# A change to a kernel

A Trainium2 kernel in raw Bass. Each change is traced through the code before it is run; then its result is given, and at the end why.

## The inputs

From the reference program:

~~~python
kernel_name = 'mk_dlrm_tower_d1_rec_r8_d7e81d'
~~~

The reference program's inputs, by name, type and shape:

~~~text
dense_ctx: float32 [512, 16]
ids: int32 [512, 32]
tbl_0: float32 [1000, 256]
tbl_1: float32 [1000, 256]
tbl_2: float32 [1250, 256]
tbl_3: float32 [12500, 256]
tbl_4: float32 [1000, 256]
tbl_5: float32 [1000, 256]
tbl_6: float32 [1000, 256]
tbl_7: float32 [1000, 256]
tbl_8: float32 [1250, 256]
tbl_9: float32 [1250, 256]
tbl_10: float32 [12500, 256]
tbl_11: float32 [1250, 256]
tbl_12: float32 [1000, 256]
tbl_13: float32 [1000, 256]
tbl_14: float32 [12500, 256]
tbl_15: float32 [12500, 256]
tbl_16: float32 [1000, 256]
tbl_17: float32 [12500, 256]
tbl_18: float32 [12500, 256]
tbl_19: float32 [1000, 256]
tbl_20: float32 [1250, 256]
tbl_21: float32 [12500, 256]
tbl_22: float32 [1250, 256]
tbl_23: float32 [12500, 256]
tbl_24: float32 [1250, 256]
tbl_25: float32 [1000, 256]
tbl_26: float32 [1000, 256]
tbl_27: float32 [1250, 256]
tbl_28: float32 [1250, 256]
tbl_29: float32 [1000, 256]
tbl_30: float32 [1250, 256]
tbl_31: float32 [1250, 256]
W_top1: float32 [512, 512]
b_top1: float32 [512]
W_top2: float32 [512, 256]
b_top2: float32 [256]
W_top3: float32 [256, 1]
~~~

## The kernel

This version passes the check below.

~~~python
from contextlib import ExitStack
import concourse.bass as bass
from concourse import mybir
F32 = mybir.dt.float32
F32R = mybir.dt.float32r
I32 = mybir.dt.int32
ALU = mybir.AluOpType
ACT = mybir.ActivationFunctionType
P = 128
QUAD = 32
def table_bases(rows):
    bases, at = [], 0
    for r in rows:
        bases.append(at)
        at += r
    return bases
def dlrm_tower(nc, ids, row_base, tables, dense_t, identity, w1_pairs, w1_dense, b1, w2, b2, w3, out):
    BATCH, F = ids.shape
    D = tables.shape[1]
    H1 = w1_pairs.shape[2]
    H2 = w2.shape[1]
    ND = dense_t.shape[0]
    SPT = P // F
    TILES = BATCH // SPT
    TPU, TPQ, TPC = 2, 4, P // SPT
    UPC, QPC = TPC // TPU, TPC // TPQ
    CHUNKS = TILES // TPC
    KD = D // P
    JJ = F // (P // QUAD)
    N1, N2 = H1 // P, H2 // P
    SPLIT_TILES = 4 * TPQ
    LAG = TPU + 1
    IDX_GROUP = TPQ
    EARLY_QUADS = 6
    L1_STEP, L2_STEP, L3_STEP = 6, 23, 27
    L1_PACE = 5
    L1_MATMULS = N1 * (JJ + 1)
    MOVE_UNIT = 2 * EARLY_QUADS + 1
    H1_UNIT, H2_UNIT, Y_UNIT = L2_STEP // TPU - 1, L3_STEP // TPU - 1, L3_STEP // TPU
    FILLERS = 16
    BLOCKS, ACT_BLOCKS = 16, 6
    MOVES = 3
    assert D == 2 * P and F == QUAD and H1 == 4 * P and TILES == P and L1_STEP + 2 * L1_MATMULS // L1_PACE < L2_STEP
    with ExitStack() as ctx:
        def sb(name, shape, dt=F32):
            return ctx.enter_context(nc.sbuf_tensor(name, shape, dt))
        def psum(name, shape):
            return ctx.enter_context(nc.psum_tensor(name, shape, F32))
        def sem(name):
            return ctx.enter_context(nc.semaphore(name))
        ids_sb = sb("ids_sb", [TILES, P], I32)
        ids_first = sb("ids_first", [P, IDX_GROUP], I32)
        ids_f = sb("ids_f", [TILES, P])
        base_sb = sb("base_sb", [P, 1])
        idx = sb("idx", [P, TILES + TPC], I32)
        idx_now = sb("idx_now", [P, TPC], I32)
        ident = sb("ident", [P, P])
        rows = sb("rows", [P, TPC, D])
        hi_lo = sb("hi_lo", [P, SPLIT_TILES * KD, 2, P], F32R)
        hi_hi = sb("hi_hi", [P, 2, TPQ, P])
        sums = sb("sums", [P, TPC, P])
        pairs = sb("pairs", [P, JJ, P])
        w1_sb = sb("w1_sb", [P, JJ, H1])
        w1d_sb = sb("w1d_sb", [ND, H1])
        dense_sb = sb("dense_sb", [ND, BATCH])
        b1_sb = sb("b1_sb", [P, N1])
        w2_sb = sb("w2_sb", [P, N1, H2])
        b2_sb = sb("b2_sb", [P, N2])
        w3_sb = sb("w3_sb", [P, N2])
        h1 = sb("h1", [P, N1, P])
        h2 = sb("h2", [P, N2, P])
        y = sb("y", [1, BATCH])
        turned = psum("turned", [P, 2, TPU * KD, P])
        gram = psum("gram", [P, 2, TPQ, 2, P])
        p1 = psum("p1", [P, N1, P])
        p2 = psum("p2", [P, 4, P])
        ids_in = sem("ids_in")
        ids_first_in = sem("ids_first_in")
        base_in = sem("base_in")
        ident_in = sem("ident_in")
        weights_in = sem("weights_in")
        ids_float = sem("ids_float")
        ids_turned = sem("ids_turned")
        idx_made = sem("idx_made")
        idx_ready = sem("idx_ready")
        row_in = [sem(f"row_in{s}") for s in range(TPC)]
        units_turned = sem("units_turned")
        units_rounded = sem("units_rounded")
        units_split = sem("units_split")
        quads_multiplied = sem("quads_multiplied")
        quads_copied = sem("quads_copied")
        quads_summed = sem("quads_summed")
        moved_act = sem("moved_act")
        moved_dve = sem("moved_dve")
        p1_done = sem("p1_done")
        h1_ready = sem("h1_ready")
        p2_done = sem("p2_done")
        h2_ready = sem("h2_ready")
        p3_done = sem("p3_done")
        y_ready = sem("y_ready")
        out_done = sem("out_done")
        SPLIT_START, SUM_START, MUL_START = 2, 2, SPLIT_TILES // TPQ
        WEIGHT_DMAS = 7
        block = ctx.enter_context(nc.Block())
        def move_pairs(copy, part, blocks):
            t0, t1 = ((0, EARLY_QUADS * TPQ), (EARLY_QUADS * TPQ, TPC))[part // 2]
            half = len(blocks) // 2
            blocks = (blocks[:half], blocks[half:], blocks)[part]
            for m in blocks:
                g, q = m // (P // QUAD), m % (P // QUAD)
                src = sums[QUAD * g:QUAD * (g + 1), t0:t1, QUAD * g + JJ * q:QUAD * g + JJ * (q + 1)]
                dst = pairs[QUAD * q:QUAD * (q + 1), :, SPT * t0 + g:SPT * t1:SPT].rearrange("p j t -> p t j")
                last = copy(dst, src)
            return last
        def split_part(u, which):
            at = (u * TPU % SPLIT_TILES) * KD
            return hi_lo[:, at:at + TPU * KD, which, :]
        def last_p1(n):
            return gram[:, n // 2, n % 2 * TPU, 0, :]
        def last_p2(n):
            return (p1, p2)[n][:, 0, :]
        last_p3 = turned[0:1, 0, 0, :]
        @block.sync
        def _(sp):
            with nc.allow_non_contiguous_dma(reason="4 tiles' ids, so that the first gathers can start"):
                sp.dma_start(ids_first[:, :], ids[0:IDX_GROUP * SPT, :].rearrange("(t b) f -> (b f) t", b=SPT)
                             ).then_inc(ids_first_in, 16)
            sp.dma_start(ids_sb[:, :], ids.rearrange("(t b) f -> t (b f)", b=SPT)).then_inc(ids_in, 16)
            sp.dma_start(w1_sb[:, :, :], w1_pairs).then_inc(weights_in, 16)
            sp.dma_start(w2_sb[:, :, :], w2.rearrange("(k p) n -> p k n", p=P)).then_inc(weights_in, 16)
            sp.wait_ge(y_ready, 1 + CHUNKS)
            sp.dma_start(out, y[:, :]).then_inc(out_done, 16)
            sp.wait_ge(out_done, 16)
        @block.gpsimd
        def _(pool):
            with pool.Fori(0, CHUNKS) as c:
                for s in range(TPC):
                    if s % IDX_GROUP == 0:
                        pool.wait_ge(idx_ready, c * (TPC // IDX_GROUP) + s // IDX_GROUP + 1)
                        nc.gpsimd.nop(nofuse=True)
                    pool.indirect_dma_start(rows[:, s, :], None, tables,
                                            bass.IndirectOffsetOnAxis(idx_now[:, s:s + 1], 0)).then_inc(row_in[s], 16)
        @block.tensor
        def _(pe):
            def turn(c, t):
                unit = c * UPC + t // TPU
                if t % TPU == 0:
                    pe.wait_ge(units_split, unit + 1)
                pe.wait_ge(row_in[t], c * 16 + 16)
                for kd in range(KD):
                    last = nc.tensor.transpose(turned[:, t // TPU % 2, t % TPU * KD + kd, :],
                                               rows[:, t, kd * P:(kd + 1) * P], ident[:, :])
                if t % TPU == TPU - 1:
                    last.then_inc(units_turned, 1)
            def multiply(c, t):
                if t % TPU == 0:
                    pe.wait_ge(units_split, c * UPC + (SPLIT_START + t // TPU + 1))
                if t % TPQ == 0:
                    pe.wait_ge(quads_summed, c * QPC + t // TPQ + 1)
                for kd in range(KD):
                    at = (t % SPLIT_TILES) * KD + kd
                    last = nc.tensor.matmul(gram[:, t // TPQ % 2, t % TPQ, :, :].rearrange("p a b -> p (a b)"),
                                            hi_lo[:, at, 0, :], hi_lo[:, at, :, :].rearrange("p a b -> p (a b)"),
                                            start=(kd == 0), stop=(kd == KD - 1))
                if t % TPQ == TPQ - 1:
                    last.then_inc(quads_multiplied, 1)
            def first_layer(c, m0, m1):
                for m in range(m0, min(m1, L1_MATMULS)):
                    if m == 0:
                        pe.wait_ge(weights_in, 16 * WEIGHT_DMAS)
                        pe.wait_ge(moved_act, c * MOVES + MOVES)
                        pe.wait_ge(moved_dve, c * MOVES + MOVES)
                    n, k = m // (JJ + 1), m % (JJ + 1)
                    cols = slice(n * P, (n + 1) * P)
                    if k == 0:
                        nc.tensor.matmul(p1[:, n, :], w1d_sb[:, cols], dense_sb[:, bass.ds(c * P, P)],
                                         start=True, stop=False)
                        continue
                    last = nc.tensor.matmul(p1[:, n, :], w1_sb[:, k - 1, cols], pairs[:, k - 1, :],
                                            start=False, stop=(k == JJ))
                    if m == L1_MATMULS - 1:
                        last.then_inc(p1_done, 1)
            def second_layer(c, n):
                if n == 0:
                    pe.wait_ge(h1_ready, c + 1)
                    pe.wait_ge(y_ready, c + 1)
                for k in range(N1):
                    last = nc.tensor.matmul(p2[:, n, :], w2_sb[:, k, n * P:(n + 1) * P], h1[:, k, :],
                                            start=(k == 0), stop=(k == N1 - 1))
                if n == N2 - 1:
                    last.then_inc(p2_done, 1)
            def third_layer(c):
                pe.wait_ge(h2_ready, c + 1)
                for k in range(N2):
                    last = nc.tensor.matmul(p2[0:1, 2, :], w3_sb[:, k:k + 1], h2[:, k, :],
                                            start=(k == 0), stop=(k == N2 - 1))
                last.then_inc(p3_done, 1)
            def chunk(c, first):
                for t in range(TPC):
                    turn(c, t)
                    if t >= LAG:
                        multiply(c, t - LAG)
                    elif not first:
                        multiply(c - 1, t - LAG + TPC)
                    if not first and t >= L1_STEP:
                        first_layer(c - 1, (t - L1_STEP) * L1_PACE // 2, (t - L1_STEP + 1) * L1_PACE // 2)
                    if not first and L2_STEP <= t < L2_STEP + N2:
                        second_layer(c - 1, t - L2_STEP)
                    if not first and t == L3_STEP:
                        third_layer(c - 1)
            nc.tensor.sem_inc(quads_multiplied, MUL_START)
            nc.tensor.sem_inc(p1_done, 1)
            pe.wait_ge(ident_in, 16)
            pe.wait_ge(ids_float, 1)
            nc.tensor.transpose(p2[:, 3, :], ids_f[:, :], ident[:, :]).then_inc(ids_turned, 1)
            chunk(0, True)
            with pe.Fori(1, CHUNKS) as c:
                chunk(c, False)
            c = CHUNKS - 1
            for t in range(TPC - LAG, TPC):
                multiply(c, t)
            for _ in range(FILLERS):
                nc.tensor.matmul(turned[:, 0, 0:2, :].rearrange("p a b -> p (a b)"), hi_lo[:, 0, 0, :],
                                 hi_lo[:, 0, :, :].rearrange("p a b -> p (a b)"), start=True, stop=True)
            pe.wait_ge(moved_act, c * MOVES + MOVES)
            pe.wait_ge(moved_dve, c * MOVES + MOVES)
            for n in range(N1):
                cols = slice(n * P, (n + 1) * P)
                nc.tensor.matmul(last_p1(n), w1d_sb[:, cols], dense_sb[:, c * P:(c + 1) * P], start=True, stop=False)
                for k in range(JJ):
                    last = nc.tensor.matmul(last_p1(n), w1_sb[:, k, cols], pairs[:, k, :],
                                            start=False, stop=(k == JJ - 1))
                last.then_inc(p1_done, 1)
            pe.wait_ge(y_ready, c + 1)
            for k in range(N1):
                pe.wait_ge(h1_ready, c + k + 1)
                for n in range(N2):
                    last = nc.tensor.matmul(last_p2(n), w2_sb[:, k, n * P:(n + 1) * P], h1[:, k, :],
                                            start=(k == 0), stop=(k == N1 - 1))
                    if k == N1 - 1:
                        last.then_inc(p2_done, 1)
            for k in range(N2):
                pe.wait_ge(h2_ready, c + k + 1)
                last = nc.tensor.matmul(last_p3, w3_sb[:, k:k + 1], h2[:, k, :], start=(k == 0), stop=(k == N2 - 1))
            last.then_inc(p3_done, 1)
        @block.scalar
        def _(act):
            def copy(dst, src):
                return nc.scalar.activation(dst, src, ACT.Copy)
            def round_unit(c, u):
                if u % 2 == 0:
                    act.wait_ge(quads_multiplied, c * QPC + u // 2 + 1)
                act.wait_ge(units_turned, c * UPC + u + 1)
                copy(split_part(u, 0), turned[:, u % 2, :, :]).then_inc(units_rounded, 1)
            def copy_quad(c, q):
                act.wait_ge(quads_summed, c * QPC + q + 1)
                act.wait_ge(quads_multiplied, c * QPC + (MUL_START + q + 1))
                copy(hi_hi[:, q % 2, :, :], gram[:, q % 2, :, 0, :]).then_inc(quads_copied, 1)
            def move(c, part):
                if part == 0:
                    act.wait_ge(p1_done, c + 1)
                act.wait_ge(quads_summed, c * QPC + (SUM_START + (EARLY_QUADS, QPC)[part // 2]))
                move_pairs(copy, part, range(0, ACT_BLOCKS)).then_inc(moved_act, 1)
            def finish_h1(c):
                act.wait_ge(weights_in, 16 * WEIGHT_DMAS)
                act.wait_ge(p1_done, c + 2)
                for n in range(N1):
                    last = nc.scalar.activation(h1[:, n, :], p1[:, n, :], ACT.Relu, bias=b1_sb[:, n:n + 1])
                last.then_inc(h1_ready, 1)
            def chunk(c, first):
                for u in range(UPC):
                    if u % 2 == 1 and u >= 3:
                        copy_quad(c, (u - 3) // 2)
                    if u == 1 and not first:
                        copy_quad(c - 1, QPC - 1)
                    round_unit(c, u)
                    if u == 1 and not first:
                        move(c - 1, 2)
                    if u == H1_UNIT and not first:
                        finish_h1(c - 1)
                    if MOVE_UNIT <= u < MOVE_UNIT + 2:
                        move(c, u - MOVE_UNIT)
            act.dma_start(base_sb[:, :], row_base).then_inc(base_in, 16)
            act.dma_start(ident[:, :], identity).then_inc(ident_in, 16)
            act.dma_start(dense_sb[:, :], dense_t).then_inc(weights_in, 16)
            act.dma_start(w1d_sb[:, :], w1_dense).then_inc(weights_in, 16)
            act.dma_start(b1_sb[:, :], b1).then_inc(weights_in, 16)
            act.dma_start(b2_sb[:, :], b2).then_inc(weights_in, 16)
            act.dma_start(w3_sb[:, :], w3).then_inc(weights_in, 16)
            chunk(0, True)
            with act.Fori(1, CHUNKS) as c:
                chunk(c, False)
            copy_quad(CHUNKS - 1, QPC - 1)
            move(CHUNKS - 1, 2)
        @block.vector
        def _(dve):
            def split_unit(c, u):
                dve.wait_ge(units_rounded, c * UPC + u + 1)
                nc.vector.tensor_tensor(split_part(u, 1), turned[:, u % 2, :, :], split_part(u, 0).bitcast(F32),
                                        ALU.subtract).then_inc(units_split, 1)
            def renew_idx(c, g):
                nc.vector.tensor_copy(idx_now[:, g * IDX_GROUP:(g + 1) * IDX_GROUP],
                                      idx[:, bass.ds(c * TPC + (TPC + g * IDX_GROUP), IDX_GROUP)]
                                      ).then_inc(idx_ready, 1)
            def sum_quad(c, q, first):
                if not first and q == 0:
                    dve.wait_ge(moved_act, c * MOVES - 1)
                if not first and q == EARLY_QUADS:
                    dve.wait_ge(moved_act, c * MOVES)
                dve.wait_ge(quads_copied, c * QPC + q + 1)
                nc.vector.scalar_tensor_tensor(out=sums[:, q * TPQ:(q + 1) * TPQ, :], in0=hi_hi[:, q % 2, :, :],
                                               scalar=0.5, in1=gram[:, q % 2, :, 1, :], op0=ALU.mult,
                                               op1=ALU.add).then_inc(quads_summed, 1)
            def move(c, part):
                if part == 0:
                    dve.wait_ge(p1_done, c + 1)
                dve.wait_ge(quads_summed, c * QPC + (SUM_START + (EARLY_QUADS, QPC)[part // 2]))
                move_pairs(nc.vector.tensor_copy, part, range(ACT_BLOCKS, BLOCKS)).then_inc(moved_dve, 1)
            def finish_h2(c):
                dve.wait_ge(weights_in, 16 * WEIGHT_DMAS)
                dve.wait_ge(p2_done, c + 1)
                for n in range(N2):
                    last = nc.vector.tensor_scalar(h2[:, n, :], p2[:, n, :], b2_sb[:, n:n + 1], 0.0, ALU.add, ALU.max)
                last.then_inc(h2_ready, 1)
            def finish_y(c):
                dve.wait_ge(p3_done, c + 1)
                nc.vector.tensor_copy(y[:, bass.ds(c * P, P)], p2[0:1, 2, :]).then_inc(y_ready, 1)
            def chunk(c, first):
                for u in range(UPC):
                    if u % 2 == 1 and u >= 3:
                        sum_quad(c, (u - 3) // 2, first)
                    if u == 1 and not first:
                        sum_quad(c - 1, QPC - 1, False)
                    split_unit(c, u)
                    if (u + 1) * TPU % IDX_GROUP == 0:
                        renew_idx(c, (u + 1) * TPU // IDX_GROUP - 1)
                    if u == 1 and not first:
                        move(c - 1, 2)
                    if u == H2_UNIT and not first:
                        finish_h2(c - 1)
                    if MOVE_UNIT <= u < MOVE_UNIT + 2:
                        move(c, u - MOVE_UNIT)
                    if u == Y_UNIT and not first:
                        finish_y(c - 1)
            nc.vector.sem_inc(units_split, SPLIT_START)
            nc.vector.sem_inc(quads_summed, SUM_START)
            nc.vector.sem_inc(y_ready, 1)
            nc.vector.memset(idx[:, TILES:], 0)
            dve.wait_ge(base_in, 16)
            dve.wait_ge(ids_first_in, 16)
            nc.vector.tensor_scalar(idx_now[:, 0:IDX_GROUP], ids_first[:, :], base_sb[:, 0:1], None,
                                    ALU.add).then_inc(idx_ready, 1)
            dve.wait_ge(ids_in, 16)
            nc.vector.tensor_copy(ids_f[:, :], ids_sb[:, :]).then_inc(ids_float, 1)
            dve.wait_ge(ids_turned, 1)
            nc.vector.tensor_scalar(idx[:, 0:TILES], p2[:, 3, :], base_sb[:, 0:1], None, ALU.add).then_inc(idx_made, 1)
            dve.wait_ge(idx_made, 1)
            nc.vector.tensor_copy(idx_now[:, IDX_GROUP:], idx[:, IDX_GROUP:TPC]
                                  ).then_inc(idx_ready, TPC // IDX_GROUP - 1)
            chunk(0, True)
            with dve.Fori(1, CHUNKS) as c:
                chunk(c, False)
            sum_quad(CHUNKS - 1, QPC - 1, False)
            move(CHUNKS - 1, 2)
            c = CHUNKS - 1
            for n in range(N1):
                dve.wait_ge(p1_done, c + n + 2)
                nc.vector.tensor_scalar(h1[:, n, :], last_p1(n), b1_sb[:, n:n + 1], 0.0, ALU.add,
                                        ALU.max).then_inc(h1_ready, 1)
            for n in range(N2):
                dve.wait_ge(p2_done, c + n + 1)
                nc.vector.tensor_scalar(h2[:, n, :], last_p2(n), b2_sb[:, n:n + 1], 0.0, ALU.add,
                                        ALU.max).then_inc(h2_ready, 1)
            dve.wait_ge(p3_done, c + 1)
            nc.vector.tensor_copy(y[:, c * P:], last_p3).then_inc(y_ready, 1)
def kernel(**inputs):
    import numpy as np
    import concourse.bacc as bacc
    from concourse.bass_utils import run_bass_kernel_spmd
    ids = np.asarray(inputs["ids"])
    fields = ids.shape[1]
    tables = [np.asarray(inputs[f"tbl_{f}"]) for f in range(fields)]
    w1, w2, w3 = (np.asarray(inputs[f"W_top{n}"]) for n in (1, 2, 3))
    n_pairs = fields * (fields - 1) // 2
    row_base = np.tile(np.array(table_bases([len(t) for t in tables]), np.float32), P // fields)[:, None]
    i, j = np.indices((fields, fields))
    a, b = np.minimum(i, j), np.maximum(i, j)
    row = np.where(i == j, n_pairs, a * fields - a * (a + 1) // 2 + b - a - 1)
    padded = np.concatenate([w1[:n_pairs], np.zeros((1, w1.shape[1]), w1.dtype)])
    order = row.reshape(fields, P // QUAD, -1).transpose(1, 0, 2).reshape(P, -1)
    arrays = {
        "ids": ids,
        "row_base": row_base,
        "tables": np.concatenate(tables),
        "dense_t": np.ascontiguousarray(np.asarray(inputs["dense_ctx"]).T),
        "identity": np.eye(P, dtype=np.float32),
        "w1_pairs": padded[order],
        "w1_dense": w1[n_pairs:],
        "b1": np.ascontiguousarray(np.asarray(inputs["b_top1"]).reshape(-1, P).T),
        "w2": w2,
        "b2": np.ascontiguousarray(np.asarray(inputs["b_top2"]).reshape(-1, P).T),
        "w3": np.ascontiguousarray(w3[:, 0].reshape(-1, P).T),
    }
    nc = bacc.Bacc("TRN2", target_bir_lowering=False, num_devices=1)
    args = [nc.dram_tensor(name, a.shape, mybir.dt.from_np(a.dtype), kind="ExternalInput").ap()
            for name, a in arrays.items()]
    out = nc.dram_tensor("out", (1, ids.shape[0]), F32, kind="ExternalOutput").ap()
    dlrm_tower(nc, *args, out)
    result = run_bass_kernel_spmd(nc, [arrays], core_ids=[0]).results[0]["out"]
    return result.reshape(-1, 1)
~~~

## The check

Each version is built for the chip and then run in the instruction-level simulator with its race detector on. The run must end, and the outputs must be finite and agree with the reference within bounds. A version can fail by a data race, a semaphore race, a deadlock, NaN or inf, wrong values, a read of memory that it has not written, or a refusal by the build. The simulator fills memory that was never written with NaN and refuses most reads of bytes that still belong to an earlier tile.

## Change 1, to the kernel above

~~~diff
--- before.py
+++ after.py
@@ -14,33 +14,45 @@
         bases.append(at)
         at += r
     return bases
-def dlrm_tower(nc, ids, row_base, tables, dense_t, identity, w1_pairs, w1_dense, b1, w2, b2, w3, out):
-    BATCH, F = ids.shape
+def dlrm_tower(nc, ids, row_base, tables, ids_small, small_tables, small_rows, spread, dense_t, identity,
+               w1_pairs, w1_dense, b1, w2, b2, w3, out):
+    FPG, SMALL = P // QUAD, ids_small.shape[0]
+    GPF = ids.shape[2]
+    F = FPG * GPF + SMALL
     D = tables.shape[1]
+    BATCH = ids_small.shape[1]
     H1 = w1_pairs.shape[2]
     H2 = w2.shape[1]
     ND = dense_t.shape[0]
     SPT = P // F
-    TILES = BATCH // SPT
-    TPU, TPQ, TPC = 2, 4, P // SPT
-    UPC, QPC = TPC // TPU, TPC // TPQ
-    CHUNKS = TILES // TPC
+    TPQ, TPG = 4, QUAD // SPT
+    GPC, TPC = P // QUAD, P // SPT
+    QPG, QPC = TPG // TPQ, TPC // TPQ
+    STEPS = GPC * GPF
+    PARTS = GPF + 1
+    SMALL_AT = 3
+    CHUNKS = BATCH // P
+    GROUPS = CHUNKS * GPC
     KD = D // P
-    JJ = F // (P // QUAD)
+    JJ = F // FPG
     N1, N2 = H1 // P, H2 // P
-    SPLIT_TILES = 4 * TPQ
-    LAG = TPU + 1
-    IDX_GROUP = TPQ
-    EARLY_QUADS = 6
-    L1_STEP, L2_STEP, L3_STEP = 6, 23, 27
+    VP, VC = small_rows.shape
+    LOADS = 4
+    HOT_SLOTS = 4
+    LOOKUP_LAG = 2
+    EARLY_QUADS = 4
+    TILES_AT = ([], [0, 1], [2], [3], [4, 5], [6, 7], [])
+    QUAD_AT = (4, 6)
+    L1_STEP, L2_STEP, L3_STEP = 8, 24, 27
     L1_PACE = 5
     L1_MATMULS = N1 * (JJ + 1)
-    MOVE_UNIT = 2 * EARLY_QUADS + 1
-    H1_UNIT, H2_UNIT, Y_UNIT = L2_STEP // TPU - 1, L3_STEP // TPU - 1, L3_STEP // TPU
+    EARLY_STEP = GPF * (EARLY_QUADS // QPG + 1) + 1
+    LATE_STEP = GPF - 1
+    H1_STEP, H2_STEP, Y_STEP = L2_STEP - 1, L2_STEP + N2 - 1, L3_STEP
     FILLERS = 16
     BLOCKS, ACT_BLOCKS = 16, 6
     MOVES = 3
-    assert D == 2 * P and F == QUAD and H1 == 4 * P and TILES == P and L1_STEP + 2 * L1_MATMULS // L1_PACE < L2_STEP
+    assert D == 2 * P and F == QUAD and H1 == 4 * P and L1_STEP + 2 * L1_MATMULS // L1_PACE < L2_STEP
     with ExitStack() as ctx:
         def sb(name, shape, dt=F32):
             return ctx.enter_context(nc.sbuf_tensor(name, shape, dt))
@@ -48,15 +60,24 @@
             return ctx.enter_context(nc.psum_tensor(name, shape, F32))
         def sem(name):
             return ctx.enter_context(nc.semaphore(name))
-        ids_sb = sb("ids_sb", [TILES, P], I32)
-        ids_first = sb("ids_first", [P, IDX_GROUP], I32)
-        ids_f = sb("ids_f", [TILES, P])
-        base_sb = sb("base_sb", [P, 1])
-        idx = sb("idx", [P, TILES + TPC], I32)
-        idx_now = sb("idx_now", [P, TPC], I32)
+        ids_sb = sb("ids_sb", [P, GROUPS, GPF], I32)
+        base_sb = sb("base_sb", [P, GPF])
+        idx = sb("idx", [P, (GROUPS + GPC) * GPF], I32)
+        idx_now = sb("idx_now", [P, STEPS], I32)
+        ids_small_sb = sb("ids_small_sb", [SMALL, BATCH], I32)
+        ids_small_r = sb("ids_small_r", [SMALL, BATCH], F32R)
+        spread_sb = sb("spread_sb", [SMALL, SMALL, VP])
+        spread_r = sb("spread_r", [SMALL, SMALL, VP], F32R)
+        small_rows_sb = sb("small_rows_sb", [VP, VC])
+        ids_all = sb("ids_all", [VP, SMALL, BATCH])
+        small_sb = sb("small_sb", [VP, SMALL, VC, D])
+        small_hi = sb("small_hi", [VP, HOT_SLOTS, D], F32R)
+        small_lo = sb("small_lo", [VP, HOT_SLOTS, D], F32R)
+        one_hot = sb("one_hot", [VP, HOT_SLOTS, BATCH], F32R)
+        looked_up = sb("looked_up", [P, KD, SMALL, BATCH])
         ident = sb("ident", [P, P])
-        rows = sb("rows", [P, TPC, D])
-        hi_lo = sb("hi_lo", [P, SPLIT_TILES * KD, 2, P], F32R)
+        rows = sb("rows", [P, STEPS, D])
+        hi_lo = sb("hi_lo", [P, 2, KD, 2, QUAD * F], F32R)
         hi_hi = sb("hi_hi", [P, 2, TPQ, P])
         sums = sb("sums", [P, TPC, P])
         pairs = sb("pairs", [P, JJ, P])
@@ -70,23 +91,30 @@
         h1 = sb("h1", [P, N1, P])
         h2 = sb("h2", [P, N2, P])
         y = sb("y", [1, BATCH])
-        turned = psum("turned", [P, 2, TPU * KD, P])
+        turned = psum("turned", [P, 2, 2 * KD, P])
         gram = psum("gram", [P, 2, TPQ, 2, P])
         p1 = psum("p1", [P, N1, P])
         p2 = psum("p2", [P, 4, P])
         ids_in = sem("ids_in")
-        ids_first_in = sem("ids_first_in")
         base_in = sem("base_in")
+        small_ids_in = sem("small_ids_in")
+        small_in = [sem(f"small_in{n}") for n in range(LOADS)]
         ident_in = sem("ident_in")
         weights_in = sem("weights_in")
-        ids_float = sem("ids_float")
-        ids_turned = sem("ids_turned")
         idx_made = sem("idx_made")
         idx_ready = sem("idx_ready")
-        row_in = [sem(f"row_in{s}") for s in range(TPC)]
-        units_turned = sem("units_turned")
-        units_rounded = sem("units_rounded")
-        units_split = sem("units_split")
+        small_ids_ready = sem("small_ids_ready")
+        ids_spread = sem("ids_spread")
+        ids_all_ready = sem("ids_all_ready")
+        small_rounded = sem("small_rounded")
+        small_split = sem("small_split")
+        small_used = sem("small_used")
+        looked_act = sem("looked_act")
+        looked_dve = sem("looked_dve")
+        row_in = [sem(f"row_in{s}") for s in range(STEPS)]
+        turned_ready = sem("turned_ready")
+        parts_rounded = sem("parts_rounded")
+        parts_split = sem("parts_split")
         quads_multiplied = sem("quads_multiplied")
         quads_copied = sem("quads_copied")
         quads_summed = sem("quads_summed")
@@ -99,7 +127,7 @@
         p3_done = sem("p3_done")
         y_ready = sem("y_ready")
         out_done = sem("out_done")
-        SPLIT_START, SUM_START, MUL_START = 2, 2, SPLIT_TILES // TPQ
+        SUM_START, MUL_START = 2, 2 * QPG
         WEIGHT_DMAS = 7
         block = ctx.enter_context(nc.Block())
         def move_pairs(copy, part, blocks):
@@ -112,20 +140,36 @@
                 dst = pairs[QUAD * q:QUAD * (q + 1), :, SPT * t0 + g:SPT * t1:SPT].rearrange("p j t -> p t j")
                 last = copy(dst, src)
             return last
-        def split_part(u, which):
-            at = (u * TPU % SPLIT_TILES) * KD
-            return hi_lo[:, at:at + TPU * KD, which, :]
+        def gathered_part(g, j, which):
+            part = hi_lo[:, g % 2, :, which, :].rearrange("p k (b f) -> p k b f", f=F)
+            return part[:, :, :, j * FPG:(j + 1) * FPG]
+        def small_part(g, which):
+            return hi_lo[:, g % 2, :, which, :].rearrange("p k (b f) -> p k b f", f=F)[:, :, :, F - SMALL:]
+        def turned_rows(s):
+            return turned[:, s % 2, 0:KD, :].rearrange("p k (f b) -> p k b f", f=FPG)
+        def looked_rows(c, g):
+            return looked_up[:, :, :, bass.ds(c * P + g * QUAD, QUAD)].rearrange("p k f b -> p k b f")
+        def part_at(j):
+            return j if j < SMALL_AT else j + 1
+        def lookup_bank(kd):
+            return gram[:, 0, kd * 2:kd * 2 + 2, :, :].rearrange("p t a b -> p (t a b)")
+        def spread_bank(k):
+            bank = (turned[0:VP, 0, :, :], turned[0:VP, 1, :, :], p1[0:VP, :, :], p2[0:VP, :, :])[k]
+            return bank.rearrange("p a b -> p (a b)")
         def last_p1(n):
-            return gram[:, n // 2, n % 2 * TPU, 0, :]
+            return gram[:, n // 2, n % 2 * (TPQ // 2), 0, :]
         def last_p2(n):
             return (p1, p2)[n][:, 0, :]
         last_p3 = turned[0:1, 0, 0, :]
         @block.sync
         def _(sp):
-            with nc.allow_non_contiguous_dma(reason="4 tiles' ids, so that the first gathers can start"):
-                sp.dma_start(ids_first[:, :], ids[0:IDX_GROUP * SPT, :].rearrange("(t b) f -> (b f) t", b=SPT)
-                             ).then_inc(ids_first_in, 16)
-            sp.dma_start(ids_sb[:, :], ids.rearrange("(t b) f -> t (b f)", b=SPT)).then_inc(ids_in, 16)
+            sp.dma_start(ids_sb[:, :, :], ids).then_inc(ids_in, 16)
+            for k in range(SMALL):
+                for n in range(LOADS):
+                    if k:
+                        sp.wait_ge(small_in[n], 16 * k)
+                    pieces = slice(n * (VC // LOADS), (n + 1) * (VC // LOADS))
+                    sp.dma_start(small_sb[:, k, pieces, :], small_tables[k, :, pieces, :]).then_inc(small_in[n], 16)
             sp.dma_start(w1_sb[:, :, :], w1_pairs).then_inc(weights_in, 16)
             sp.dma_start(w2_sb[:, :, :], w2.rearrange("(k p) n -> p k n", p=P)).then_inc(weights_in, 16)
             sp.wait_ge(y_ready, 1 + CHUNKS)
@@ -134,36 +178,48 @@
         @block.gpsimd
         def _(pool):
             with pool.Fori(0, CHUNKS) as c:
-                for s in range(TPC):
-                    if s % IDX_GROUP == 0:
-                        pool.wait_ge(idx_ready, c * (TPC // IDX_GROUP) + s // IDX_GROUP + 1)
+                for s in range(STEPS):
+                    if s % GPF == 0:
+                        pool.wait_ge(idx_ready, c * GPC + s // GPF + 1)
                         nc.gpsimd.nop(nofuse=True)
                     pool.indirect_dma_start(rows[:, s, :], None, tables,
                                             bass.IndirectOffsetOnAxis(idx_now[:, s:s + 1], 0)).then_inc(row_in[s], 16)
         @block.tensor
         def _(pe):
-            def turn(c, t):
-                unit = c * UPC + t // TPU
-                if t % TPU == 0:
-                    pe.wait_ge(units_split, unit + 1)
-                pe.wait_ge(row_in[t], c * 16 + 16)
+            def turn(c, s, first):
+                g, j = s // GPF, s % GPF
+                if not (first and g == 0):
+                    before = PARTS * g + (part_at(j - 2) if j >= 2 else part_at(j - 2 + GPF) - PARTS)
+                    pe.wait_ge(parts_split, c * (PARTS * GPC) + before + 1)
+                elif j >= 2:
+                    pe.wait_ge(parts_split, j - 1)
+                pe.wait_ge(row_in[s], c * 16 + 16)
                 for kd in range(KD):
-                    last = nc.tensor.transpose(turned[:, t // TPU % 2, t % TPU * KD + kd, :],
-                                               rows[:, t, kd * P:(kd + 1) * P], ident[:, :])
-                if t % TPU == TPU - 1:
-                    last.then_inc(units_turned, 1)
-            def multiply(c, t):
-                if t % TPU == 0:
-                    pe.wait_ge(units_split, c * UPC + (SPLIT_START + t // TPU + 1))
+                    last = nc.tensor.transpose(turned[:, s % 2, kd, :], rows[:, s, kd * P:(kd + 1) * P], ident[:, :])
+                last.then_inc(turned_ready, 1)
+            def multiply(c, g, t):
+                if t == 0:
+                    pe.wait_ge(parts_split, (c * GPC + g + 1) * PARTS)
                 if t % TPQ == 0:
-                    pe.wait_ge(quads_summed, c * QPC + t // TPQ + 1)
+                    pe.wait_ge(quads_summed, c * QPC + QPG * g + t // TPQ + 1)
+                cols = slice(t * P, (t + 1) * P)
                 for kd in range(KD):
-                    at = (t % SPLIT_TILES) * KD + kd
-                    last = nc.tensor.matmul(gram[:, t // TPQ % 2, t % TPQ, :, :].rearrange("p a b -> p (a b)"),
-                                            hi_lo[:, at, 0, :], hi_lo[:, at, :, :].rearrange("p a b -> p (a b)"),
-                                            start=(kd == 0), stop=(kd == KD - 1))
+                    last = nc.tensor.matmul(gram[:, t // TPQ, t % TPQ, :, :], hi_lo[:, g % 2, kd, 0, cols],
+                                            hi_lo[:, g % 2, kd, :, cols], start=(kd == 0), stop=(kd == KD - 1))
                 if t % TPQ == TPQ - 1:
                     last.then_inc(quads_multiplied, 1)
+            def look_up(k, first):
+                for v in range(VC):
+                    slot = v % HOT_SLOTS
+                    pe.wait_ge(small_split, k * VC + v + 1)
+                    for part, operand in enumerate((small_hi, small_lo)):
+                        for kd in range(KD):
+                            if v == 0 and part == 0 and not first:
+                                pe.wait_ge((looked_act, looked_dve)[kd], k)
+                            last = nc.tensor.matmul(lookup_bank(kd), operand[:, slot, kd * P:(kd + 1) * P],
+                                                    one_hot[:, slot, :], start=(v == 0 and part == 0),
+                                                    stop=(v == VC - 1 and part == 1))
+                    last.then_inc(small_used, 1)
             def first_layer(c, m0, m1):
                 for m in range(m0, min(m1, L1_MATMULS)):
                     if m == 0:
@@ -196,32 +252,45 @@
                                             start=(k == 0), stop=(k == N2 - 1))
                 last.then_inc(p3_done, 1)
             def chunk(c, first):
-                for t in range(TPC):
-                    turn(c, t)
-                    if t >= LAG:
-                        multiply(c, t - LAG)
-                    elif not first:
-                        multiply(c - 1, t - LAG + TPC)
-                    if not first and t >= L1_STEP:
-                        first_layer(c - 1, (t - L1_STEP) * L1_PACE // 2, (t - L1_STEP + 1) * L1_PACE // 2)
-                    if not first and L2_STEP <= t < L2_STEP + N2:
-                        second_layer(c - 1, t - L2_STEP)
-                    if not first and t == L3_STEP:
+                for s in range(STEPS):
+                    g, j = s // GPF, s % GPF
+                    if not (first and g == 0):
+                        turn(c, s, first)
+                        for t in TILES_AT[j]:
+                            if g:
+                                multiply(c, g - 1, t)
+                            else:
+                                multiply(c - 1, GPC - 1, t)
+                    if not first and s >= L1_STEP:
+                        first_layer(c - 1, (s - L1_STEP) * L1_PACE // 2, (s - L1_STEP + 1) * L1_PACE // 2)
+                    if not first and L2_STEP <= s < L2_STEP + N2:
+                        second_layer(c - 1, s - L2_STEP)
+                    if not first and s == L3_STEP:
                         third_layer(c - 1)
             nc.tensor.sem_inc(quads_multiplied, MUL_START)
             nc.tensor.sem_inc(p1_done, 1)
+            pe.wait_ge(small_ids_ready, 2)
+            for k in range(SMALL):
+                nc.tensor.matmul(spread_bank(k), spread_r[:, k, :], ids_small_r[:, :],
+                                 start=True, stop=True).then_inc(ids_spread, 1)
+            look_up(0, True)
             pe.wait_ge(ident_in, 16)
-            pe.wait_ge(ids_float, 1)
-            nc.tensor.transpose(p2[:, 3, :], ids_f[:, :], ident[:, :]).then_inc(ids_turned, 1)
+            pe.wait_ge(ids_all_ready, SMALL)
+            for j in range(GPF):
+                turn(0, j, True)
+            with pe.Fori(1, SMALL) as k:
+                look_up(k, False)
+            pe.wait_ge(looked_act, SMALL)
+            pe.wait_ge(looked_dve, SMALL)
             chunk(0, True)
             with pe.Fori(1, CHUNKS) as c:
                 chunk(c, False)
             c = CHUNKS - 1
-            for t in range(TPC - LAG, TPC):
-                multiply(c, t)
+            for t in range(TPG):
+                multiply(c, GPC - 1, t)
             for _ in range(FILLERS):
-                nc.tensor.matmul(turned[:, 0, 0:2, :].rearrange("p a b -> p (a b)"), hi_lo[:, 0, 0, :],
-                                 hi_lo[:, 0, :, :].rearrange("p a b -> p (a b)"), start=True, stop=True)
+                nc.tensor.matmul(turned[:, 0, 0:2, :].rearrange("p a b -> p (a b)"), hi_lo[:, 0, 0, 0, 0:P],
+                                 hi_lo[:, 0, 0, 0, 0:2 * P], start=True, stop=True)
             pe.wait_ge(moved_act, c * MOVES + MOVES)
             pe.wait_ge(moved_dve, c * MOVES + MOVES)
             for n in range(N1):
@@ -247,11 +316,14 @@
         def _(act):
             def copy(dst, src):
                 return nc.scalar.activation(dst, src, ACT.Copy)
-            def round_unit(c, u):
-                if u % 2 == 0:
-                    act.wait_ge(quads_multiplied, c * QPC + u // 2 + 1)
-                act.wait_ge(units_turned, c * UPC + u + 1)
-                copy(split_part(u, 0), turned[:, u % 2, :, :]).then_inc(units_rounded, 1)
+            def round_gather(c, s):
+                g, j = s // GPF, s % GPF
+                if j == 0:
+                    act.wait_ge(quads_multiplied, c * QPC + QPG * (g + 1))
+                act.wait_ge(turned_ready, c * STEPS + s + 1)
+                copy(gathered_part(g, j, 0), turned_rows(s)).then_inc(parts_rounded, 1)
+            def round_small(c, g):
+                copy(small_part(g, 0), looked_rows(c, g)).then_inc(parts_rounded, 1)
             def copy_quad(c, q):
                 act.wait_ge(quads_summed, c * QPC + q + 1)
                 act.wait_ge(quads_multiplied, c * QPC + (MUL_START + q + 1))
@@ -267,41 +339,82 @@
                 for n in range(N1):
                     last = nc.scalar.activation(h1[:, n, :], p1[:, n, :], ACT.Relu, bias=b1_sb[:, n:n + 1])
                 last.then_inc(h1_ready, 1)
+            def copy_ids(k):
+                act.wait_ge(ids_spread, k + 1)
+                copy(ids_all[:, k, :], spread_bank(k)).then_inc(ids_all_ready, 1)
+            def round_small_table(k, first):
+                for v in range(VC):
+                    if v % (VC // LOADS) == 0:
+                        act.wait_ge(small_in[v * LOADS // VC], k * 16 + 16)
+                    if not (first and v < HOT_SLOTS):
+                        act.wait_ge(small_used, k * VC + (v - HOT_SLOTS + 1))
+                    copy(small_hi[:, v % HOT_SLOTS, :], small_sb[:, k, v, :]
+                         if first else small_sb[:, bass.ds(k, 1), v, :]).then_inc(small_rounded, 1)
+                    if v == LOOKUP_LAG and not first:
+                        copy_looked(k - 1)
+            def copy_looked(k):
+                act.wait_ge(small_used, k * VC + VC)
+                copy(looked_up[:, 0, bass.ds(k, 1), :], lookup_bank(0)).then_inc(looked_act, 1)
             def chunk(c, first):
-                for u in range(UPC):
-                    if u % 2 == 1 and u >= 3:
-                        copy_quad(c, (u - 3) // 2)
-                    if u == 1 and not first:
-                        copy_quad(c - 1, QPC - 1)
-                    round_unit(c, u)
-                    if u == 1 and not first:
+                for s in range(STEPS):
+                    g, j = s // GPF, s % GPF
+                    if j == SMALL_AT:
+                        round_small(c, g)
+                    if j in QUAD_AT and not (first and g == 0):
+                        q = QUAD_AT.index(j)
+                        if g:
+                            copy_quad(c, QPG * (g - 1) + q)
+                        else:
+                            copy_quad(c - 1, QPG * (GPC - 1) + q)
+                    if not (first and g == 0):
+                        round_gather(c, s)
+                    if s == LATE_STEP and not first:
                         move(c - 1, 2)
-                    if u == H1_UNIT and not first:
+                    if s == H1_STEP and not first:
                         finish_h1(c - 1)
-                    if MOVE_UNIT <= u < MOVE_UNIT + 2:
-                        move(c, u - MOVE_UNIT)
+                    if EARLY_STEP <= s < EARLY_STEP + 2:
+                        move(c, s - EARLY_STEP)
             act.dma_start(base_sb[:, :], row_base).then_inc(base_in, 16)
+            act.dma_start(ids_small_sb[:, :], ids_small).then_inc(small_ids_in, 16)
+            act.dma_start(spread_sb[:, :, :], spread).then_inc(small_ids_in, 16)
+            act.dma_start(small_rows_sb[:, :], small_rows).then_inc(small_ids_in, 16)
             act.dma_start(ident[:, :], identity).then_inc(ident_in, 16)
             act.dma_start(dense_sb[:, :], dense_t).then_inc(weights_in, 16)
             act.dma_start(w1d_sb[:, :], w1_dense).then_inc(weights_in, 16)
             act.dma_start(b1_sb[:, :], b1).then_inc(weights_in, 16)
             act.dma_start(b2_sb[:, :], b2).then_inc(weights_in, 16)
             act.dma_start(w3_sb[:, :], w3).then_inc(weights_in, 16)
+            for k in range(SMALL):
+                copy_ids(k)
+            round_small_table(0, True)
+            for j in range(GPF):
+                round_gather(0, j)
+            with act.Fori(1, SMALL) as k:
+                round_small_table(k, False)
+            copy_looked(SMALL - 1)
+            act.wait_ge(looked_act, SMALL)
+            act.wait_ge(looked_dve, SMALL)
             chunk(0, True)
             with act.Fori(1, CHUNKS) as c:
                 chunk(c, False)
+            copy_quad(CHUNKS - 1, QPC - 2)
             copy_quad(CHUNKS - 1, QPC - 1)
             move(CHUNKS - 1, 2)
         @block.vector
         def _(dve):
-            def split_unit(c, u):
-                dve.wait_ge(units_rounded, c * UPC + u + 1)
-                nc.vector.tensor_tensor(split_part(u, 1), turned[:, u % 2, :, :], split_part(u, 0).bitcast(F32),
-                                        ALU.subtract).then_inc(units_split, 1)
+            def split_gather(c, s):
+                g, j = s // GPF, s % GPF
+                dve.wait_ge(parts_rounded, c * (PARTS * GPC) + (PARTS * g + part_at(j) + 1))
+                nc.vector.tensor_tensor(gathered_part(g, j, 1), turned_rows(s), gathered_part(g, j, 0).bitcast(F32),
+                                        ALU.subtract).then_inc(parts_split, 1)
+            def split_small(c, g, first):
+                at = GPF if first and g == 0 else SMALL_AT
+                dve.wait_ge(parts_rounded, c * (PARTS * GPC) + (PARTS * g + at + 1))
+                nc.vector.tensor_tensor(small_part(g, 1), looked_rows(c, g), small_part(g, 0).bitcast(F32),
+                                        ALU.subtract).then_inc(parts_split, 1)
             def renew_idx(c, g):
-                nc.vector.tensor_copy(idx_now[:, g * IDX_GROUP:(g + 1) * IDX_GROUP],
-                                      idx[:, bass.ds(c * TPC + (TPC + g * IDX_GROUP), IDX_GROUP)]
-                                      ).then_inc(idx_ready, 1)
+                nc.vector.tensor_copy(idx_now[:, g * GPF:(g + 1) * GPF],
+                                      idx[:, bass.ds(c * STEPS + (STEPS + g * GPF), GPF)]).then_inc(idx_ready, 1)
             def sum_quad(c, q, first):
                 if not first and q == 0:
                     dve.wait_ge(moved_act, c * MOVES - 1)
@@ -325,41 +438,73 @@
             def finish_y(c):
                 dve.wait_ge(p3_done, c + 1)
                 nc.vector.tensor_copy(y[:, bass.ds(c * P, P)], p2[0:1, 2, :]).then_inc(y_ready, 1)
+            def split_small_table(k, first):
+                for v in range(VC):
+                    slot = v % HOT_SLOTS
+                    if not (first and v < HOT_SLOTS):
+                        dve.wait_ge(small_used, k * VC + (v - HOT_SLOTS + 1))
+                    nc.vector.tensor_scalar(one_hot[:, slot, :], ids_all[:, bass.ds(k, 1), :],
+                                            small_rows_sb[:, v:v + 1], None, ALU.is_equal)
+                    dve.wait_ge(small_rounded, k * VC + v + 1)
+                    nc.vector.tensor_tensor(small_lo[:, slot, :], small_sb[:, bass.ds(k, 1), v, :],
+                                            small_hi[:, slot, :].bitcast(F32), ALU.subtract).then_inc(small_split, 1)
+                    if v == LOOKUP_LAG and not first:
+                        copy_looked(k - 1)
+            def copy_looked(k):
+                dve.wait_ge(small_used, k * VC + VC)
+                nc.vector.tensor_copy(looked_up[:, 1, bass.ds(k, 1), :], lookup_bank(1)).then_inc(looked_dve, 1)
             def chunk(c, first):
-                for u in range(UPC):
-                    if u % 2 == 1 and u >= 3:
-                        sum_quad(c, (u - 3) // 2, first)
-                    if u == 1 and not first:
-                        sum_quad(c - 1, QPC - 1, False)
-                    split_unit(c, u)
-                    if (u + 1) * TPU % IDX_GROUP == 0:
-                        renew_idx(c, (u + 1) * TPU // IDX_GROUP - 1)
-                    if u == 1 and not first:
+                for s in range(STEPS):
+                    g, j = s // GPF, s % GPF
+                    if j == SMALL_AT:
+                        split_small(c, g, first)
+                    if j in QUAD_AT and not (first and g == 0):
+                        q = QUAD_AT.index(j)
+                        if g:
+                            sum_quad(c, QPG * (g - 1) + q, first)
+                        else:
+                            sum_quad(c - 1, QPG * (GPC - 1) + q, False)
+                    if not (first and g == 0):
+                        split_gather(c, s)
+                        if j == GPF - 1:
+                            renew_idx(c, g)
+                    if s == LATE_STEP and not first:
                         move(c - 1, 2)
-                    if u == H2_UNIT and not first:
+                    if s == H2_STEP and not first:
                         finish_h2(c - 1)
-                    if MOVE_UNIT <= u < MOVE_UNIT + 2:
-                        move(c, u - MOVE_UNIT)
-                    if u == Y_UNIT and not first:
+                    if EARLY_STEP <= s < EARLY_STEP + 2:
+                        move(c, s - EARLY_STEP)
+                    if s == Y_STEP and not first:
                         finish_y(c - 1)
-            nc.vector.sem_inc(units_split, SPLIT_START)
             nc.vector.sem_inc(quads_summed, SUM_START)
             nc.vector.sem_inc(y_ready, 1)
-            nc.vector.memset(idx[:, TILES:], 0)
+            nc.vector.memset(idx[:, GROUPS * GPF:], 0)
+            dve.wait_ge(ids_in, 16)
             dve.wait_ge(base_in, 16)
-            dve.wait_ge(ids_first_in, 16)
-            nc.vector.tensor_scalar(idx_now[:, 0:IDX_GROUP], ids_first[:, :], base_sb[:, 0:1], None,
-                                    ALU.add).then_inc(idx_ready, 1)
-            dve.wait_ge(ids_in, 16)
-            nc.vector.tensor_copy(ids_f[:, :], ids_sb[:, :]).then_inc(ids_float, 1)
-            dve.wait_ge(ids_turned, 1)
-            nc.vector.tensor_scalar(idx[:, 0:TILES], p2[:, 3, :], base_sb[:, 0:1], None, ALU.add).then_inc(idx_made, 1)
+            nc.vector.tensor_tensor(idx_now[:, 0:GPF], ids_sb[:, 0, :], base_sb[:, :], ALU.add).then_inc(idx_ready, 1)
+            nc.vector.tensor_tensor(idx[:, 0:GROUPS * GPF].rearrange("p (g j) -> p g j", j=GPF), ids_sb[:, :, :],
+                                    base_sb[:, None, :].broadcast_to([P, GROUPS, GPF]), ALU.add).then_inc(idx_made, 1)
+            dve.wait_ge(small_ids_in, 48)
+            nc.vector.tensor_copy(ids_small_r[:, :], ids_small_sb[:, :]).then_inc(small_ids_ready, 1)
+            nc.vector.tensor_copy(spread_r[:, :, :], spread_sb[:, :, :]).then_inc(small_ids_ready, 1)
             dve.wait_ge(idx_made, 1)
-            nc.vector.tensor_copy(idx_now[:, IDX_GROUP:], idx[:, IDX_GROUP:TPC]
-                                  ).then_inc(idx_ready, TPC // IDX_GROUP - 1)
+            nc.vector.tensor_copy(idx_now[:, GPF:], idx[:, GPF:STEPS]).then_inc(idx_ready, GPC - 1)
+            dve.wait_ge(ids_all_ready, SMALL)
+            split_small_table(0, True)
+            for j in range(GPF):
+                dve.wait_ge(parts_rounded, j + 1)
+                nc.vector.tensor_tensor(gathered_part(0, j, 1), turned_rows(j), gathered_part(0, j, 0).bitcast(F32),
+                                        ALU.subtract).then_inc(parts_split, 1)
+            renew_idx(0, 0)
+            with dve.Fori(1, SMALL) as k:
+                split_small_table(k, False)
+            copy_looked(SMALL - 1)
+            dve.wait_ge(looked_act, SMALL)
+            dve.wait_ge(looked_dve, SMALL)
             chunk(0, True)
             with dve.Fori(1, CHUNKS) as c:
                 chunk(c, False)
+            sum_quad(CHUNKS - 1, QPC - 2, False)
             sum_quad(CHUNKS - 1, QPC - 1, False)
             move(CHUNKS - 1, 2)
             c = CHUNKS - 1
@@ -377,21 +522,34 @@
     import numpy as np
     import concourse.bacc as bacc
     from concourse.bass_utils import run_bass_kernel_spmd
+    n_small, pieces = 4, 8
     ids = np.asarray(inputs["ids"])
-    fields = ids.shape[1]
+    batch, fields = ids.shape
     tables = [np.asarray(inputs[f"tbl_{f}"]) for f in range(fields)]
     w1, w2, w3 = (np.asarray(inputs[f"W_top{n}"]) for n in (1, 2, 3))
     n_pairs = fields * (fields - 1) // 2
-    row_base = np.tile(np.array(table_bases([len(t) for t in tables]), np.float32), P // fields)[:, None]
-    i, j = np.indices((fields, fields))
+    by_size = sorted(range(fields), key=lambda f: len(tables[f]))
+    small = sorted(by_size[:n_small])
+    gathered = [f for f in range(fields) if f not in small]
+    at = np.array(gathered + small)
+    v = len(tables[small[0]])
+    assert all(len(tables[f]) == v for f in small) and v % pieces == 0 and v // pieces <= P
+    per_gather = P // QUAD
+    ids_gathered = ids[:, gathered].reshape(batch // QUAD, QUAD, -1, per_gather).transpose(3, 1, 0, 2)
+    base = np.array(table_bases([len(tables[f]) for f in gathered]), np.float32)
+    i, j = np.meshgrid(at, at, indexing="ij")
     a, b = np.minimum(i, j), np.maximum(i, j)
     row = np.where(i == j, n_pairs, a * fields - a * (a + 1) // 2 + b - a - 1)
     padded = np.concatenate([w1[:n_pairs], np.zeros((1, w1.shape[1]), w1.dtype)])
     order = row.reshape(fields, P // QUAD, -1).transpose(1, 0, 2).reshape(P, -1)
     arrays = {
-        "ids": ids,
-        "row_base": row_base,
-        "tables": np.concatenate(tables),
+        "ids": np.ascontiguousarray(ids_gathered.reshape(P, batch // QUAD, -1)),
+        "row_base": np.repeat(base.reshape(-1, per_gather).T, QUAD, axis=0),
+        "tables": np.concatenate([tables[f] for f in gathered]),
+        "ids_small": np.ascontiguousarray(ids[:, small].T),
+        "small_tables": np.stack([tables[f] for f in small]).reshape(n_small, v // pieces, pieces, -1),
+        "small_rows": np.arange(v, dtype=np.float32).reshape(-1, pieces),
+        "spread": np.repeat(np.eye(n_small, dtype=np.float32)[:, :, None], v // pieces, axis=2),
         "dense_t": np.ascontiguousarray(np.asarray(inputs["dense_ctx"]).T),
         "identity": np.eye(P, dtype=np.float32),
         "w1_pairs": padded[order],
@@ -404,7 +562,7 @@
     nc = bacc.Bacc("TRN2", target_bir_lowering=False, num_devices=1)
     args = [nc.dram_tensor(name, a.shape, mybir.dt.from_np(a.dtype), kind="ExternalInput").ap()
             for name, a in arrays.items()]
-    out = nc.dram_tensor("out", (1, ids.shape[0]), F32, kind="ExternalOutput").ap()
+    out = nc.dram_tensor("out", (1, batch), F32, kind="ExternalOutput").ap()
     dlrm_tower(nc, *args, out)
     result = run_bass_kernel_spmd(nc, [arrays], core_ids=[0]).results[0]["out"]
     return result.reshape(-1, 1)
~~~

### Trace

1. Hunks in order.
 - Signature and constants: four small tables leave the gather path. The old assert's TILES = P with SPT = 4 gives BATCH 512. So GPF 7, STEPS 28, CHUNKS 4, GPC 4, GROUPS 16, TPG 8, QPG 2, QPC 8, PARTS 8.
 - Buffers: `small_sb`, `small_hi/lo`, `one_hot`, `ids_all`, `looked_up` are added. `rows` shrinks to 28 slots, and `hi_lo` becomes two group buffers.
 - Semaphores: `units_*` become `turned_ready`, `parts_rounded`, `parts_split`; the lookup semaphores are new.
 - sync and gpsimd: new id layout, `small_in[n]` loads, 28 gathers per chunk.
 - PE, ACT, DVE: spread and lookup prologue, then a per-step chunk.
 - Host: field reorder `at`, new arrays.

2. Space. SBUF bytes per partition: rows 28672, hi_lo 32768, small_sb 32768 (VC = 8), ids_all 8192, small_hi/lo 8192, one_hot 8192, looked_up 16384, sums 16384, w1 16384. The rest (hi_hi, pairs, w2 if H2 is 256, ids, spread, h1, y and so on) comes to about 31 KB. The total is near 199 KB against about 212,800 bytes usable, so about 13 KB remains. PSUM: turned 2 banks, gram 4, p1 1, p2 1, which is exactly 8. `lookup_bank(kd)` is 2·2·128·4 = 2048 bytes, one bank each; each `spread_bank` is one bank too.

3. Index path. Host partition order is (field in gather, sample), and `base.reshape(-1, 4).T` repeated 32 times agrees. `idx_now[:, 0:7]` gives `idx_ready` 1, and the other three groups add 3. Pool needs 1..4 in chunk 0. `renew_idx(0, 0)` gives 5, which is chunk 1's first need. May a renewal overwrite indices still in use? It follows the split of the group's gather 6, hence PE's transposes, hence each `row_in[s]`. The last renewal reads idx up to 84+28+21+7 = 140 = 20·7, in range, its tail zeroed by the memset.

4. Id spreading. PE waits `small_ids_ready` 2, after both DVE casts; `small_ids_in` 48 covers three DMAs. Four matmuls write turned 0, turned 1, p1 and p2. ACT waits `ids_spread` k+1 and copies. PE's first reuse of turned is in `turn(0, j, True)`, after `ids_all_ready` ≥ 4. Row numbers below 1024 need few mantissa bits, so the rounded format should keep them exact.

5. Lookup, k = 0. ACT writes slot v, DVE writes one_hot and small_lo and raises `small_split`, and PE waits v+1. Slot reuse at v = 4 waits `small_used` 1, PE's finished use of slot 0. Could ACT overwrite small_hi under DVE's read? PE's use came after `small_split`, which came after that read.
 For k = 1, v = 0 the wait is 8−3 = 5, matching use v = 4. PE waits `looked_act` 1 for bank 0 and `looked_dve` 1 for bank 1. Both copies sit after v = 2, whose slot wait is 7, and they wait for 8; PE reached 8 at the end of `look_up(0, True)`, before its k loop. No cycle. At the last table, both copies wait 32.

6. Shared small loads. `small_in[n]` is used four times, but SP waits 16·k before the next load on it, so there is one DMA in flight per semaphore and ACT's `k * 16 + 16` is unambiguous. The Trainium skill's DMA page warns against two in flight on one semaphore; this line avoids that. `weights_in` counts 2 + 5 = 7 DMAs and is waited only at 112.

7. Prologue turning. `turn(0, j)` for j ≥ 2 waits `parts_split` j−1, the split of gather j−2 in the same bank. ACT rounds each first, and DVE waits `parts_rounded` j+1. Group 0's small part comes eighth; `at = GPF` makes DVE wait for 8. Then group 1, j = 0 waits 8−2+1 = 7 and j = 1 waits 8, both met once `split_small(0, 0)` runs, which needs nothing from PE's chunk.

8. Middle trip, c = 1, g = 2. j = 2: before = 16, wait 32+17 = 49, the split of j = 0. j = 5: part_at(3) = 4, wait 53; DVE's fifth part there is gather 3 after the small part, so it matches. c = 1, g = 0, j = 0 waits 31 and j = 1 waits 32, the last two parts of chunk 0.

9. hi_lo reuse. ACT at j = 0 waits `quads_multiplied` c·8 + 2(g+1); with MUL_START 4 this means groups through g−2 are multiplied, the buffer's previous owner. Multiplication of g−1 finishes at PE j = 5, so the wait is met. DVE writes only after `parts_rounded`. Every multiply group waits all 8 parts of its group.

10. gram. The quad wait `QPG * g + t // TPQ + 1` with SUM_START 2 means quad Q−2 has been summed, the same two banks. First quad ends at PE j = 3, copied at ACT j = 4; second ends at j = 5, copied at j = 6. PE's turn at j = 5 needs the split of j = 3, which precedes no later copy. No cycle, and DVE's sum waits `quads_copied`. Lookup use of gram ends before chunk 0 because PE waits both looked semaphores at 4.

11. sums and pairs. EARLY_STEP = 7·3+1 = 22. Parts 0 and 1 of chunk c−1 make `moved_act` 3c−1, which `sum_quad(c, 0)` awaits; quad 4 awaits 3c, reached at step 6. First layer: 36 matmuls from step 8 end at step 22 (m 35). ACT's `move(c, 0)` at 22 awaits `p1_done`; PE's turn 22 needs split 20, already passed. finish_h1 at 23, PE second layer at 24 and 25, finish_h2 at 25, third layer at 27, finish_y at 27: each producer precedes its waiter.

12. Tail. Eight tiles of group 3 are multiplied, and quads 6 and 7 are copied and summed. Fillers write turned bank 0 after `parts_split` 128, so no reader remains. `last_p1` uses tile offsets 0 and 2, four separate banks, after all moves.

13. Layout and legality. `turned_rows` and `gathered_part` are both [P, 2, 32, 4]; `small_part` and `looked_rows` are too. Tile columns are 4 samples by 32 fields, as before, and `order` follows `at`. The hi plus lo lookup restores the row closely. Each two-input DVE op has at most one PSUM input. `small_sb[:, bass.ds(k, 1), v, :]` has an extra unit axis against [VP, D]; whether the builder accepts equal sizes with unequal ranks is not visible, nor is any rule for rounded-format matmuls with K = 4. The Trainium skill does not say.

14. Weighing. No ordering hole, cycle or wrong index emerged. The riskiest new access is the overwrite of a gram lookup bank between tables, closed by `pe.wait_ge((looked_act, looked_dve)[kd], k)`. The remaining doubt is a builder refusal over operand shapes or the rounded format. The forecast is a pass.

Verdict before the run: it passes the check (chance of passing: 78 in 100).

### Result

The version passed the check.

## Why change 1 passed

A near version failed with a data race:

~~~text
RaceCondition: Single-core race (core 0)
READ(hi_lo) without proper synchronization with prior op WRITE(hi_lo) which is Activation instruction #58, but this READ is only synchronized with Activation instructions through #57.
Prior Instruction I-1097 : ACT Activation wait:S[looked_dve]>=4 out=[dt.float32r@hi_lo_set+28:[[8192, 128], [2048, 2], [32, 32], [1, 4]]] in=[dt.float32@looked_up_set:[[4096, 128], [2048, 2], [1, 32], [512, 4]], 0, 1, 0] func=ActivationFunctionType.Copy  update:S[parts_rounded]++1
[cut]
~~~

From that version to this one:

~~~diff
--- before.py
+++ after.py
@@ -408,6 +408,7 @@
                 nc.vector.tensor_tensor(gathered_part(g, j, 1), turned_rows(s), gathered_part(g, j, 0).bitcast(F32),
                                         ALU.subtract).then_inc(parts_split, 1)
-            def split_small(c, g):
-                dve.wait_ge(parts_rounded, c * (PARTS * GPC) + (PARTS * g + SMALL_AT + 1))
+            def split_small(c, g, first):
+                at = GPF if first and g == 0 else SMALL_AT
+                dve.wait_ge(parts_rounded, c * (PARTS * GPC) + (PARTS * g + at + 1))
                 nc.vector.tensor_tensor(small_part(g, 1), looked_rows(c, g), small_part(g, 0).bitcast(F32),
                                         ALU.subtract).then_inc(parts_split, 1)
@@ -457,5 +458,5 @@
                     g, j = s // GPF, s % GPF
                     if j == SMALL_AT:
-                        split_small(c, g)
+                        split_small(c, g, first)
                     if j in QUAD_AT and not (first and g == 0):
                         q = QUAD_AT.index(j)
~~~

The riskiest place is the small part of group 0 in chunk 0. In every later group `round_small` runs at `j == SMALL_AT`, so it is the fourth part, and `SMALL_AT + 1` is the right count. In group 0 the prologue rounds all seven gathers first (`parts_rounded` 7), and the small part comes eighth. `at = GPF if first and g == 0 else SMALL_AT` makes DVE wait for 8.

The near version waited for 0 + 0 + 3 + 1 = 4, which the prologue had already met, so nothing held the DVE read until ACT's write was done. The message names that write. I-1097 waits `S[looked_dve]>=4`, the wait just before `chunk(0, True)`. It writes `hi_lo_set+28` (28 = `F - SMALL`, first buffer) from `looked_up_set`, and raises `parts_rounded`, so it is `round_small(0, 0)`. The reader is cut; it is likely the subtract in `split_small`, because only its wait differs. Synchronization through #57 likely comes from `dve.wait_ge(looked_act, SMALL)`.

The deciding rule comes from the code and the message: where one engine's writes each raise a shared semaphore by 1, a wait for N on it proves one of those writes only if that write is among the first N increments in issue order.

The trace in hindsight. The forecast was right. Step 7 decided it: "Group 0's small part comes eighth" and "`at = GPF` makes DVE wait for 8", the line that separates this version from the near one.

Step 9 errs in one inference: "Multiplication of g−1 finishes at PE j = 5, so the wait is met". The wait 2(g+1) less `MUL_START` 4 counts quads only through group g−2, which finished at j = 5 of the previous group's steps. Step 10's "which precedes no later copy" is misworded: the split of j = 3 comes before the copies at j = 4 and j = 6 and waits on neither, so its "No cycle" still holds.

Step 2 guessed H2 as 256. Step 13 left operand ranks and the K = 4 rounded matmul open; the pass settles them for this build and simulator. A chip was not run.

To carry over. When a prologue runs some increments of a shared semaphore ahead of their usual place, recount every wait on it for that first trip: a position valid in the steady loop may already be met before the awaited write is issued.
